# A change to a kernel

A Trainium2 kernel in Tile for eight cores. Each change is traced through the code before it is run; then its result is given, and at the end why.

## The inputs

From the reference program:

~~~python
kernel_name = 'mk_vit_tower_d1_tok_img512_r4_1a7c7f'
~~~

The reference program's inputs, by name, type and shape, before any split over the cores:

~~~text
x: bfloat16 [32, 1, 128, 128]
L0_tok_W1_w: bfloat16 [128, 256]
L0_tok_W1_b: bfloat16 [128]
L0_tok_W1_sw: bfloat16 [128, 256]
L0_tok_W1_sb: bfloat16 [128]
L0_tok_W2_w: bfloat16 [128, 256]
L0_tok_W2_b: bfloat16 [128]
L0_tok_W2_sw: bfloat16 [128, 256]
L0_tok_W2_sb: bfloat16 [128]
L0_tok_W3_w: bfloat16 [128, 128]
L0_tok_W3_b: bfloat16 [128]
L0_tok_eps_in1: bfloat16 [256]
L0_tok_eps_out1: bfloat16 [128]
L0_tok_eps_in2: bfloat16 [256]
L0_tok_eps_out2: bfloat16 [128]
L0_attn_kernel: bfloat16 [24, 128, 64]
L0_attn_head_kernel: bfloat16 [512, 128]
L0_ffn_ln_g: bfloat16 [128]
L0_ffn_ln_b: bfloat16 [128]
L0_ffn_w_r: bfloat16 [8, 128]
L0_ffn_b_r: bfloat16 [8]
L0_ffn_W1: bfloat16 [8, 128, 512]
L0_ffn_b1: bfloat16 [8, 512]
L0_ffn_W2: bfloat16 [8, 512, 128]
L0_ffn_b2: bfloat16 [8, 128]
~~~

## The kernel

This version passes the check below.

~~~python
import math
import numpy as np
import ml_dtypes
import concourse.bass as bass
import concourse.tile as tile
from concourse import mybir
from concourse.libnrt import PhysicalAddress, get_dma_mask_from_physical, logical_to_physical_core_id
ACT = mybir.ActivationFunctionType
ALU = mybir.AluOpType
BF = mybir.dt.bfloat16
F32 = mybir.dt.float32
AX = mybir.AxisListType
EPS = 1e-5
_AXES = ("core_a", "core_b", "hbm")
def input_shard_spec():
    return {"x": (_AXES, None, None, None)}
def _hadamard(n):
    h = np.ones((1, 1))
    while h.shape[0] < n:
        h = np.block([[h, h], [h, -h]])
    return h
def _split(a):
    hi = a.astype(ml_dtypes.bfloat16).astype(np.float64)
    lo = (a - hi).astype(ml_dtypes.bfloat16).astype(np.float64)
    return hi, lo
def _constants():
    H = _hadamard(128)
    hz = H / 16.0
    hz[:, 0] = 0.0
    h8 = H / 8.0
    eye = np.eye(128)
    pos = np.arange(64, dtype=np.float64)[:, None]
    div = np.exp(np.arange(0, 128, 2, dtype=np.float64) * (-math.log(10000.0) / 128))
    ang = pos * div
    pe = np.stack([np.sin(ang), np.cos(ang)], axis=-1).reshape(64, 128)
    pel = np.concatenate(_split(pe @ h8), axis=0)
    j0 = np.full((128, 128), 1.0 / 256.0)
    j0[0, :] = 0.0
    one = np.ones((128, 128))
    one[:, 0] = 0.0
    return [("eye", eye), ("h8", h8), ("hz", hz), ("j0", j0), ("pel", pel), ("one", one)]
def kernel(tc, ins, outs):
    nc = tc.nc
    out = outs[0]
    with (
        tc.tile_pool(name="sb", bufs=1) as sb,
        tc.tile_pool(name="ps", bufs=1, space=bass.MemoryType.PSUM) as pp,
    ):
        off = {}
        group = _constants()
        arr = np.concatenate([a for _, a in group], axis=1).astype(ml_dtypes.bfloat16)
        cst = sb.tile([128, arr.shape[1]], BF, name="cst")
        o = 0
        for n, a in group:
            off[n] = cst[:, o : o + a.shape[1]]
            o += a.shape[1]
        nc.gpsimd.dma_start(out=cst[:], in_=nc.inline_tensor(arr, name="kconst")[:])
        x_sb = sb.tile([128, 512], BF, name="x_sb")
        eps = sb.tile([128, 6], BF, name="eps")
        with nc.allow_non_contiguous_dma(reason="small columns"):
            xap = ins["x"][:, 0, :, :].rearrange("b (pr c iq il) w -> c iq (b pr) (il w)", pr=8, c=2, iq=4, il=2)
            for l in range(2):
                nc.sync.dma_start(out=eps[:, 4 + l : 5 + l], in_=ins[f"L0_tok_eps_out{l + 1}"][:].rearrange("(p o) -> p o", o=1))
            for l in range(2):
                nc.sync.dma_start(out=eps[:, 2 * l : 2 * l + 2], in_=ins[f"L0_tok_eps_in{l + 1}"][:].rearrange("(c p) -> p c", c=2))
            for c in range(2):
                nc.gpsimd.dma_start(out=x_sb[:, 256 * c : 256 * c + 256], in_=xap[c])
        recv = sb.tile([128, 7, 256], BF, name="recv")
        nc.vector.memset(recv[:].bitcast(mybir.dt.uint32), 0)
        with tc.collective(replica_groups=[list(range(8))], shared_outs=[recv[:]], sems=1) as cc:
            outt = _compute(tc, nc, sb, pp, ins, off, x_sb, eps)
            rows = out[:, :, :].rearrange("(r b) l d -> r (b l) d", r=8)
            nc.sync.dma_start(
                out=rows[0].rearrange("(p t) d -> p (t d)", t=2), in_=outt[:].rearrange("p t d -> p (t d)")
            )
            (recv_sem,) = cc.sems
            for arm in tc.SwitchCoreId([mybir.EngineType.Pool], n=512):
                rank = arm.logical % 8
                base = arm.logical - rank
                if rank == 0:
                    cc.wait_entry_barrier(synchronizes=[recv[:]])
                    total = 0
                    for r in range(1, 8):
                        p = logical_to_physical_core_id(base + r, arm.node_id_4, trn_type="TRN2")
                        total += bin(get_dma_mask_from_physical(p, arm.pa.phys)).count("1")
                    cc.wait_inc(recv_sem, total, acquire=[recv[:]])
                else:
                    ph = logical_to_physical_core_id(base, arm.node_id_4, trn_type="TRN2")
                    pa = PhysicalAddress.from_phys(ph, node_id=arm.node_id_4)
                    cc.remote_dma(
                        recv[:, rank - 1, :],
                        outt[:].rearrange("p t d -> p (t d)"),
                        remote_sem=recv_sem,
                        pid=pa.pnc,
                        routing_id=pa.rid,
                        dma_engine_mask=get_dma_mask_from_physical(arm.pa.phys, ph),
                    )
            nc.sync.dma_start(
                out=rows[1:8].rearrange("r (p t) d -> p r (t d)", t=2),
                in_=recv[:],
            )
def _compute(tc, nc, sb, pp, ins, C, x_sb, eps):
    with tc.manual_schedule():
        return _body(tc, nc, sb, pp, ins, C, x_sb, eps)
def _body(tc, nc, sb, pp, ins, off, x_sb, eps):
    def C(n):
        return off[n]
    sw = sb.tile([128, 2, 256], BF, name="sw")
    w = sb.tile([128, 2, 256], BF, name="w")
    bcol = sb.tile([128, 4], BF, name="bcol")
    lncol = sb.tile([128, 3], BF, name="lncol")
    w3 = sb.tile([128, 128], BF, name="w3")
    kern = sb.tile([128, 3, 8, 64], BF, name="kern")
    wo = sb.tile([128, 4, 128], BF, name="wo")
    w1 = sb.tile([128, 8, 512], BF, name="w1")
    w2 = sb.tile([128, 8, 4, 128], BF, name="w2")
    b1row = sb.tile([1, 4096], BF, name="b1row")
    b2 = sb.tile([128, 128], BF, name="b2")
    gtb = sb.tile([128, 2, 128], BF, name="gtb")
    wr = sb.tile([8, 128], BF, name="wr")
    br = sb.tile([1, 8], BF, name="br")
    warm = sb.tile([128, 512], BF, name="warm")
    ones = sb.tile([1, 256], BF, name="ones")
    sy, gp = nc.sync, nc.gpsimd
    def cvec(ap):
        return ap[:].rearrange("(p o) -> p o", o=1)
    def fl(t):
        return t.rearrange("p a b -> p (a b)")
    nc.vector.memset(warm[:].bitcast(mybir.dt.uint32), 0)
    nc.vector.memset(ones[:], 1.0)
    mxb = sb.tile([128, 2, 8], BF, name="mxb")
    neg = sb.tile([128, 128], BF, name="neg")
    nc.vector.memset(b2[:].bitcast(mybir.dt.uint32), 0)
    nc.vector.memset(fl(gtb[:]).bitcast(mybir.dt.uint32), 0)
    epsc = sb.tile([128, 2], F32, name="epsc")
    nc.vector.memset(epsc[:, 0:1], EPS)
    nc.vector.memset(epsc[:, 1:2], EPS * EPS)
    with nc.allow_non_contiguous_dma(reason="small columns"):
        sy.dma_start(out=w[:, 0, :], in_=ins["L0_tok_W1_w"][:, :])
        sy.dma_start(out=sw[:, 0, :], in_=ins["L0_tok_W1_sw"][:, :])
        sy.dma_start(out=w[:, 1, :], in_=ins["L0_tok_W2_w"][:, :])
        sy.dma_start(out=sw[:, 1, :], in_=ins["L0_tok_W2_sw"][:, :])
        gp.dma_start(out=bcol[:, 0:1], in_=cvec(ins["L0_tok_W1_b"]))
        gp.dma_start(out=bcol[:, 1:2], in_=cvec(ins["L0_tok_W2_b"]))
        gp.dma_start(out=bcol[:, 3:4], in_=cvec(ins["L0_tok_W2_sb"]))
        sy.dma_start(out=bcol[:, 2:3], in_=cvec(ins["L0_tok_W1_sb"]))
        sy.dma_start(out=w3[:], in_=ins["L0_tok_W3_w"][:, :])
        kd = ins["L0_attn_kernel"][:, :, :].rearrange("(h a) d k -> a d h k", a=3)
        sy.dma_start(out=kern[:, 0], in_=kd[0])
        sy.dma_start(out=lncol[:, 2:3], in_=cvec(ins["L0_tok_W3_b"]))
        sy.dma_start(out=kern[:, 1], in_=kd[1])
        sy.dma_start(out=wo[:], in_=ins["L0_attn_head_kernel"][:, :].rearrange("(c p) d -> p c d", p=128))
        sy.dma_start(out=kern[:, 2], in_=kd[2])
        sy.dma_start(out=lncol[:, 0:1], in_=cvec(ins["L0_ffn_ln_g"]))
        sy.dma_start(out=lncol[:, 1:2], in_=cvec(ins["L0_ffn_ln_b"]))
        sy.dma_start(out=wr[:], in_=ins["L0_ffn_w_r"][:, :])
        sy.dma_start(out=br[:], in_=ins["L0_ffn_b_r"][:].unsqueeze(0))
        w1d = ins["L0_ffn_W1"][:, :, :].rearrange("e d f -> d e f")
        sy.dma_start(out=b1row[:], in_=ins["L0_ffn_b1"][:, :].rearrange("e f -> (e f)").unsqueeze(0))
        sy.dma_start(out=w1[:, 0:4, :], in_=w1d[:, 0:4, :])
        sy.dma_start(out=w1[:, 4:8, :], in_=w1d[:, 4:8, :])
        w2d = ins["L0_ffn_W2"][:, :, :].rearrange("e (p c) d -> p e c d", c=4)
        sy.dma_start(out=w2[:, 0:4], in_=w2d[:, 0:4])
        sy.dma_start(out=w2[:, 4:8], in_=w2d[:, 4:8])
        gp.dma_start(out=b2[0:8, :], in_=ins["L0_ffn_b2"][:, :])
    ps = pp.tile([128, 8, 512], F32, name="ps")
    hacc = ps[:, 0, :]
    misc = ps[:, 1, :]
    h1 = hacc[:, 0:256]
    order = [2, 3, 4, 5, 6, 7]
    held = {}
    def bank(b=None):
        if b is None:
            b = order[0]
        order.remove(b)
        ap = ps[:, b, :]
        held[id(ap)] = (ap, b)
        return ap
    def done(ap):
        order.append(held.pop(id(ap))[1])
    def act_ev(out_ap, ap, in_ap=None):
        nc.scalar.copy(out_ap, ap if in_ap is None else in_ap)
        done(ap)
    def dve_ev(out_ap, ap, in_ap=None):
        nc.vector.tensor_copy(out_ap, ap if in_ap is None else in_ap)
        done(ap)
    def fill(n, t=None):
        for _ in range(n):
            nc.tensor.matmul(misc if t is None else t, lhsT=warm[:, 0:128], rhs=warm[:], start=True, stop=True)
    mm = nc.tensor.matmul
    xT = sb.tile([128, 2, 256], BF, name="xT")
    atS = sb.tile([128, 2, 4, 128], BF, name="atS")
    bS = sb.tile([128, 2, 4, 128], BF, name="bS")
    w1r = sb.tile([128, 8, 512], BF, name="w1r")
    wrr = sb.tile([128, 8], BF, name="wrr")
    nc.scalar.preload_act_table_set("sqrt_and_others")
    fill(5)
    eabs = sb.tile([128, 6], F32, name="eabs")
    ert = sb.tile([128, 6], F32, name="ert")
    esg = sb.tile([128, 6], F32, name="esg")
    fe = sb.tile([128, 6], F32, name="fe")
    def noise_a(a, b):
        e = eps[:, a:b]
        nc.vector.scalar_tensor_tensor(eabs[:, a:b], e, -1.0, e, op0=ALU.mult, op1=ALU.max)
        nc.scalar.activation(ert[:, a:b], eabs[:, a:b], ACT.Sqrt)
        nc.vector.tensor_scalar(esg[:, a:b], e, 0.0, 2.0, op0=ALU.is_ge, op1=ALU.mult)
    def noise_b(a, b):
        nc.vector.scalar_tensor_tensor(fe[:, a:b], esg[:, a:b], -1.0, ert[:, a:b], op0=ALU.add, op1=ALU.mult)
    xv = x_sb[:].rearrange("p (c il pc j) -> p c pc il j", c=2, il=2, pc=8, j=16)
    def patch(c):
        nc.vector.transpose(out=xT[:, c, :].rearrange("p (bp pc) -> p pc bp", pc=8), in_=xv[:, c])
    noise_a(4, 6)
    noise_b(4, 6)
    dg = sb.tile([128, 2, 128], BF, name="dg")
    for l in range(2):
        nc.vector.tensor_scalar(dg[:, l, :], C("eye"), fe[:, 4 + l : 5 + l], None, op0=ALU.mult)
    noise_a(0, 4)
    nc.scalar.preload_act_table_set("mish")
    patch(0)
    noise_b(0, 4)
    wn = sb.tile([128, 2, 2, 128], BF, name="wn")
    bn = sb.tile([128, 2], F32, name="bn")
    wT = sb.tile([128, 2, 2, 128], BF, name="wT")
    w3T = sb.tile([128, 128], BF, name="w3T")
    def noisy_pe(l):
        wb = bank()
        wtp = wb.bitcast(BF)
        swp = bank()
        for c in range(2):
            nc.tensor.transpose(wtp[:, c * 128 : (c + 1) * 128], w[:, l, c * 128 : (c + 1) * 128], C("eye"))
        for c in range(2):
            mm(swp[:, c * 128 : (c + 1) * 128], lhsT=sw[:, l, c * 128 : (c + 1) * 128], rhs=dg[:, l, :], start=True, stop=True)
        return wb, swp
    def noisy_dve(l, swp):
        for c in range(2):
            cs = slice(c * 128, c * 128 + 128)
            nc.vector.scalar_tensor_tensor(wn[:, l, c, :], swp[:, cs], fe[:, 2 * l + c : 2 * l + c + 1], wT[:, l, c, :], op0=ALU.mult, op1=ALU.add)
        done(swp)
    def noisy_b(l):
        nc.vector.scalar_tensor_tensor(bn[:, l : l + 1], bcol[:, 2 + l : 3 + l], fe[:, 4 + l : 5 + l], bcol[:, l : l + 1], op0=ALU.mult, op1=ALU.add)
    def tok_mm(l):
        g = bank()
        for c in range(2):
            mm(g[:, 0:256], lhsT=wn[:, l, c, :], rhs=xT[:, c, :], start=(c == 0), stop=(c == 1))
        return g
    wb0, swp0 = noisy_pe(0)
    wb1, swp1 = noisy_pe(1)
    dve_ev(fl(wT[:, 0]), wb0, wb0.bitcast(BF)[:, 0:256])
    patch(1)
    noisy_dve(0, swp0)
    dve_ev(fl(wT[:, 1]), wb1, wb1.bitcast(BF)[:, 0:256])
    noisy_b(0)
    noisy_dve(1, swp1)
    gi0 = tok_mm(0)
    mish = sb.tile([128, 256], F32, name="mish")
    nc.scalar.activation(mish[:], gi0[:, 0:256], ACT.Mish, bias=bn[:, 0:1])
    done(gi0)
    nc.scalar.preload_act_table_set("natural_log_exp_and_others")
    w3p = bank()
    mm(w3p[:, 0:128], lhsT=w3[:], rhs=C("h8"), start=True, stop=True)
    gi1 = tok_mm(1)
    for k in range(2):
        mm(h1, lhsT=C("pel"), rhs=C("eye")[:, 64 * k : 64 * k + 64].unsqueeze(1).broadcast_to((128, 4, 64)), start=(k == 0), stop=False, skip_group_check=True)
    dve_ev(w3T[:], w3p, w3p[:, 0:128])
    noisy_b(1)
    act = sb.tile([128, 256], BF, name="act")
    nc.vector.scalar_tensor_tensor(act[:], gi1[:, 0:256], bn[:, 1:2], mish[:], op0=ALU.add, op1=ALU.mult)
    done(gi1)
    nc.gpsimd.tensor_scalar(neg[:], C("eye"), -1.0, None, op0=ALU.mult)
    def qkv(a):
        pq = bank()
        for c in range(4):
            mm(pq[:, c * 128 : (c + 1) * 128], lhsT=kern[:, a, 2 * c : 2 * c + 2, :], rhs=C("hz"), start=True, stop=True)
        return pq, sb.tile([128, 4, 128], BF, name=f"qkvT{a}")
    def pair(L, Rr, par):
        pb_ = bank()
        for c in range(4):
            rs = slice(64 * par, 64 * par + 64)
            mm(pb_[:, c * 128 : (c + 1) * 128], lhsT=L[rs, c, :], rhs=Rr[rs, c, :], start=True, stop=True)
        return pb_
    pq, qT = qkv(0)
    nc.vector.tensor_scalar(fl(qT[:]), pq, 0.125, None, op0=ALU.mult)
    done(pq)
    mm(h1, lhsT=C("h8"), rhs=lncol[:, 2:3].broadcast_to((128, 256)), start=False, stop=False, skip_group_check=True)
    mm(h1, lhsT=w3T[:], rhs=act[:], start=False, stop=True, skip_group_check=True)
    sq1 = sb.tile([128, 256], BF, name="sq1")
    nc.scalar.activation(sq1[:], h1, ACT.Square)
    pk, kT = qkv(1)
    dve_ev(fl(kT[:]), pk)
    vp1 = bank()
    mm(vp1[:, 0:256], lhsT=C("j0"), rhs=sq1[:], start=True, stop=True)
    lnv = sb.tile([128, 256], F32, name="lnv")
    nc.scalar.activation(lnv[:], vp1[:, 0:256], ACT.Ln, bias=epsc[:, 0:1])
    done(vp1)
    rstd = sb.tile([128, 256], F32, name="rstd")
    nc.scalar.activation(rstd[:], lnv[:], ACT.Exp, scale=-0.5)
    pa0 = pair(kT, qT, 0)
    pa1 = pair(kT, qT, 1)
    wob = bank()
    woT_p = wob.bitcast(BF)
    for c in range(4):
        nc.tensor.transpose(woT_p[:, c * 128 : (c + 1) * 128], wo[:, c, :], C("eye"))
    woT = sb.tile([128, 512], BF, name="woT")
    act_ev(fl(atS[:, 1]), pa1)
    nc.vector.tensor_copy(fl(atS[:, 0, 0:2]), pa0[:, 0:256])
    xh = sb.tile([128, 256], BF, name="xh")
    nc.vector.tensor_tensor(xh[:], h1, rstd[:], op=ALU.mult)
    dve_ev(fl(atS[:, 0, 2:4]), pa0, pa0[:, 256:512])
    dve_ev(woT[:], wob, woT_p[:, 0:512])
    t1 = sb.tile([128, 128], BF, name="t1")
    gcol = sb.tile([128, 1], F32, name="gcol")
    nc.gpsimd.tensor_copy(gcol[:], lncol[:, 0:1])
    nc.gpsimd.tensor_scalar(t1[:, 1:128], C("hz")[:, 1:128], gcol[:], None, op0=ALU.mult)
    nc.gpsimd.tensor_copy(t1[:, 0:1], lncol[:, 1:2])
    pvv, vT = qkv(2)
    act_ev(fl(vT[:]), pvv)
    u = sb.tile([128, 8, 256], BF, name="u")
    for p in range(2):
        ts = slice(128 * p, 128 * p + 128)
        for g in range(2):
            pu = bank()
            for q in range(4):
                h = 4 * g + q
                mm(pu[:, q * 128 : (q + 1) * 128], lhsT=atS[:, h % 2, h // 2, :], rhs=xh[:, ts], start=True, stop=True)
            (dve_ev if g == 1 else act_ev)(u[:, 4 * g : 4 * g + 4, ts], pu, pu.rearrange("p (a b) -> p a b", a=4))
    S = []
    def scores(p):
        s = bank()
        S.append(s)
        for hf in range(2):
            im = 2 * p + hf
            mm(
                s[64 * hf : 64 * hf + 64, :], lhsT=xh[:, im * 64 : im * 64 + 64],
                rhs=u[:, :, im * 64 : im * 64 + 64].rearrange("d h t -> d t h"), start=True, stop=True,
            )
    woQ_p = bank()
    for c in range(4):
        mm(woQ_p[:, c * 128 : (c + 1) * 128], lhsT=woT[:, c * 128 : (c + 1) * 128], rhs=C("h8"), start=True, stop=True)
    woQ = sb.tile([128, 4, 128], BF, name="woQ")
    act_ev(fl(woQ[:]), woQ_p)
    scores(0)
    scores(1)
    mx, sm, pr, rs_, rc, pn, pt = ({} for _ in range(7))
    def bch(ap):
        return ap.unsqueeze(1).broadcast_to((128, 64, 8))
    def smax(p):
        with nc.allow_low_precision("the row maximum is rounded to bf16"):
            nc.vector.tensor_reduce(mxb[:, p, :], S[p].rearrange("p (t h) -> p h t", h=8), axis=AX.X, op=ALU.max)
    def ssub(p):
        mm(S[p], lhsT=neg[:], rhs=bch(mxb[:, p, :]), start=False, stop=True, skip_group_check=True)
    def sexp(p):
        pr[p] = sb.tile([128, 64, 8], BF, name=f"pr{p}")
        nc.scalar.activation(fl(pr[p][:]), S[p], ACT.Exp)
        done(S[p])
    def ssum(p):
        rs_[p] = sb.tile([128, 8], F32, name=f"rs{p}")
        nc.vector.tensor_reduce(rs_[p][:], pr[p][:].rearrange("p t h -> p h t"), axis=AX.X, op=ALU.add)
    def srec(p):
        rc[p] = sb.tile([128, 8], BF, name=f"rc{p}")
        with nc.allow_low_precision("softmax weights are rounded to bf16"):
            nc.vector.reciprocal(rc[p][:], rs_[p][:])
    def smul(p):
        pn[p] = sb.tile([128, 64, 8], BF, name=f"pn{p}")
        for g in range(2):
            hs_ = slice(4 * g, 4 * g + 4)
            nc.vector.tensor_tensor(pn[p][:, :, hs_], pr[p][:, :, hs_], rc[p][:, hs_].unsqueeze(1).broadcast_to((128, 64, 4)), op=ALU.mult)
    def strn(p):
        ptb = bank()
        pt_p = ptb.bitcast(BF)
        for h in range(8):
            r0 = 64 * (h % 2)
            nc.tensor.transpose(pt_p[r0 : r0 + 64, (h // 2) * 128 : (h // 2) * 128 + 128], pn[p][:, :, h], C("eye"))
        pt[p] = sb.tile([128, 4, 128], BF, name=f"pt{p}")
        return ptb
    def pt_ev(p, pt_p, ev):
        ev(fl(pt[p][:]), pt_p, pt_p.bitcast(BF)[:, 0:512])
    vS = sb.tile([128, 4, 4, 128], BF, name="vS")
    def values(im, ev):
        pv = bank()
        for par in range(2):
            mm(pv[64 * par : 64 * par + 64, :], lhsT=xh[:, im * 64 : im * 64 + 64], rhs=fl(bS[:, par]), start=True, stop=True)
        ev(fl(vS[:, im]), pv)
    def pv_mm(p):
        for hf in range(2):
            im = 2 * p + hf
            for c in range(4):
                mm(hacc[:, im * 64 : im * 64 + 64], lhsT=vS[:, im, c, :], rhs=pt[p][:, c, hf * 64 : hf * 64 + 64], start=False, stop=(c == 3), skip_group_check=True)
    def fold(e, b=None):
        pw = bank(b)
        mm(pw, lhsT=t1[:], rhs=w1[:, e, :], start=True, stop=True)
        return pw
    def fold_b(e):
        nc.gpsimd.tensor_tensor(w1r[0:1, e, :], w1r[0:1, e, :], b1row[0:1, e * 512 : (e + 1) * 512], op=ALU.add)
    def fold_ev(e, pw, ev):
        ev(w1r[:, e, :], pw)
        fold_b(e)
    smax(0)
    smax(1)
    pb0 = pair(vT, woQ, 0)
    pb1 = pair(vT, woQ, 1)
    act_ev(fl(bS[:, 0]), pb0)
    dve_ev(fl(bS[:, 1]), pb1)
    ssub(0)
    ssub(1)
    sexp(0)
    sexp(1)
    ssum(0)
    ssum(1)
    srec(0)
    srec(1)
    smul(0)
    smul(1)
    for im in range(4):
        values(im, act_ev)
    wrT = sb.tile([128, 8], BF, name="wrT")
    mm(misc[:, 448:456], lhsT=wr[:], rhs=C("eye")[0:8, 0:8], start=True, stop=True)
    f0 = fold(0)
    f1 = fold(1)
    f2 = fold(2)
    act_ev(w1r[:, 0, :], f0)
    q0 = strn(0)
    q1 = strn(1)
    f3 = fold(3, 3)
    f5 = fold(5)
    nc.vector.tensor_copy(wrT[:], misc[:, 448:456])
    pt_ev(0, q0, dve_ev)
    pt_ev(1, q1, dve_ev)
    act_ev(w1r[:, 1, :], f1)
    act_ev(w1r[:, 2, :], f2)
    fold_b(0)
    fold_b(1)
    pv_mm(0)
    pv_mm(1)
    mm(misc[:, 456:464], lhsT=t1[:], rhs=wrT[:], start=True, stop=True)
    f6 = fold(6, 6)
    rb = bank(2)
    mm(rb[:, 0:256], lhsT=C("eye")[0:1, :], rhs=ones[:], start=True, stop=False, skip_group_check=True)
    dve_ev(w1r[:, 3, :], f3)
    nc.vector.tensor_copy(wrr[:], misc[:, 456:464])
    nc.gpsimd.tensor_tensor(wrr[0:1, :], wrr[0:1, :], br[0:1, :], op=ALU.add)
    sq2 = sb.tile([128, 256], BF, name="sq2")
    nc.scalar.activation(sq2[:], h1, ACT.Square)
    for t in range(2):
        mm(misc[:, 480 + t : 481 + t], lhsT=sq2[:].rearrange("d (p t) -> d t p", t=2)[:, t], rhs=C("j0")[:, 1:2], start=True, stop=True)
    fill(3, ps[:, 5, :])
    lnr = sb.tile([128, 4], F32, name="lnr")
    nc.scalar.activation(lnr[:, 0:2], misc[:, 480:482], ACT.Ln, bias=epsc[:, 1:2], scale=1.0 + EPS)
    nc.scalar.activation(lnr[:, 2:4], misc[:, 480:482], ACT.Ln, bias=epsc[:, 0:1])
    rr = sb.tile([128, 4], F32, name="rr")
    nc.scalar.activation(rr[:], lnr[:], ACT.Exp, scale=-0.5)
    nc.scalar.preload_act_table_set("gelu_and_others")
    def perm(ap):
        return ap.rearrange("d (p t) -> d p t", t=2)
    h2f = sb.tile([128, 2, 128], F32, name="h2f")
    h2b = sb.tile([128, 2, 128], BF, name="h2b")
    n2 = sb.tile([128, 2, 128], BF, name="n2")
    nc.vector.tensor_copy(h2f[:].rearrange("d t p -> d p t"), perm(h1))
    nc.gpsimd.tensor_copy(h2b[:], h2f[:])
    nc.gpsimd.tensor_copy(fl(h2f[0:1, :, :]), ones[:])
    fold_b(2)
    dve_ev(w1r[:, 6, :], f6)
    fold_b(3)
    dr = sb.tile([128, 2, 128], BF, name="dr")
    for t in range(2):
        nc.vector.tensor_scalar(dr[:, t, :], C("eye"), rr[:, t : t + 1], None, op0=ALU.mult)
        mm(rb[:, t * 128 : t * 128 + 128], lhsT=C("one"), rhs=dr[:, t, :], start=False, stop=True, skip_group_check=True)
    mm(hacc, lhsT=t1[:], rhs=w1[:, 4, :], start=True, stop=True)
    held[id(hacc)] = (hacc, 0)
    fold_ev(5, f5, act_ev)
    nc.vector.tensor_tensor(fl(n2[:]), fl(h2f[:]), rb[:, 0:256], op=ALU.mult)
    done(rb)
    r1c = sb.tile([128, 2], F32, name="r1c")
    nc.vector.tensor_scalar(r1c[:], rr[:, 2:4], 0.5, 0.5, op0=ALU.mult, op1=ALU.add)
    hs = {}
    def mm1(e):
        b = 2 + 2 * (e % 2)
        hp = ps[:, b : b + 2, :].rearrange("p a (c t) -> p (a c) t", c=2)
        for c in range(4):
            mm(hp[:, c, :], lhsT=w1r[:, e, :].rearrange("p (f c) -> p c f", c=4)[:, c], rhs=fl(n2[:]), start=True, stop=True)
        h = sb.tile([128, 4, 2, 128], BF, name="hid", tag="hid", bufs=3)
        if e < 7:
            nc.scalar.activation(h[:].rearrange("p c t b -> p (c t b)"), fl(hp), ACT.Gelu)
        else:
            for t in range(2):
                nc.scalar.activation(h[:, :, t, :], hp.rearrange("p c (t b) -> p c t b", t=2)[:, :, t, :], ACT.Gelu)
        hs[e] = h
    for t in range(2):
        mm(misc[:, 448 + 8 * t : 456 + 8 * t], lhsT=n2[:, t, :], rhs=wrr[:], start=True, stop=True)
    mm1(0)
    lg = sb.tile([128, 2, 8], F32, name="lg")
    nc.vector.tensor_copy(fl(lg[:]), misc[:, 448:464])
    v8 = sb.tile([128, 2, 8], F32, name="v8")
    for t in range(2):
        nc.vector.max(v8[:, t, :], lg[:, t, :])
    df = sb.tile([128, 2], F32, name="df")
    nc.vector.tensor_tensor(df[:], v8[:, :, 0], v8[:, :, 1], op=ALU.subtract)
    th = sb.tile([128, 2], F32, name="th")
    nc.scalar.activation(th[:], df[:], ACT.Tanh, scale=0.5)
    f7 = fold(7, 7)
    mm1(1)
    for t in range(2):
        mm(misc[:, t * 160 : t * 160 + 128], lhsT=h2b[:, t, :], rhs=C("h8"), start=True, stop=True)
        mm(misc[:, t * 160 + 128 : t * 160 + 129], lhsT=h2b[:, t, :], rhs=C("eye")[:, 0:1], start=True, stop=True)
    ge0 = sb.tile([128, 2, 8], F32, name="ge0")
    ge1 = sb.tile([128, 2, 8], F32, name="ge1")
    def bc(ap):
        return ap.unsqueeze(2).broadcast_to((128, 2, 8))
    nc.vector.tensor_tensor(ge0[:], lg[:], bc(v8[:, :, 0]), op=ALU.is_ge)
    nc.vector.tensor_tensor(ge1[:], lg[:], bc(v8[:, :, 1]), op=ALU.is_ge)
    fold_ev(4, hacc, dve_ev)
    fold_b(6)
    mu = sb.tile([128, 2], F32, name="mu")
    acc = sb.tile([128, 2, 128], F32, name="acc")
    g1 = sb.tile([128, 2], F32, name="g1")
    gt = sb.tile([128, 2, 8], F32, name="gt")
    nc.vector.tensor_scalar(g1[:], th[:], -0.5, 0.5, op0=ALU.mult, op1=ALU.add)
    nc.vector.tensor_tensor(ge0[:], ge0[:], bc(th[:]), op=ALU.mult)
    nc.vector.tensor_tensor(ge0[:], ge0[:], bc(g1[:]), op=ALU.add)
    nc.vector.tensor_tensor(gt[:], ge0[:], ge1[:], op=ALU.mult)
    fold_ev(7, f7, dve_ev)
    for t in range(2):
        nc.vector.scalar_tensor_tensor(mu[:, t : t + 1], misc[:, t * 160 + 128 : t * 160 + 129], -1.0 / 16.0, rr[:, 2 + t : 3 + t], op0=ALU.mult, op1=ALU.mult)
    for t in range(2):
        nc.vector.tensor_scalar(acc[:, t, :], misc[:, t * 160 : t * 160 + 128], r1c[:, t : t + 1], mu[:, t : t + 1], op0=ALU.mult, op1=ALU.add)
    gT = sb.tile([128, 2, 128], BF, name="gT")
    gTp = misc[:, 256:384]
    outt = sb.tile([128, 2, 128], BF, name="outt")
    def mm2(e):
        yp = [ps[:, (0, 6, 7)[e % 3] if e < 7 or t == 0 else 2, t * 128 : t * 128 + 128] for t in range(2)]
        for t in range(2):
            for c in range(4):
                mm(yp[t], lhsT=hs[e][:, c, t, :], rhs=w2[:, e, c, :], start=(c == 0), stop=(c == 3))
        return yp
    def comb(e, yp):
        dst = outt if e == 7 else acc
        for t in range(2):
            nc.vector.scalar_tensor_tensor(dst[:, t, :], yp[t], gt[:, t, e : e + 1], acc[:, t, :], op0=ALU.mult, op1=ALU.add)
    for e in range(8):
        if e + 2 < 8:
            mm1(e + 2)
        yp = mm2(e)
        comb(e, yp)
        if e == 0:
            nc.vector.tensor_copy(gtb[:, :, 0:8], gt[:])
        if e == 2:
            for t in range(2):
                nc.tensor.transpose(gTp.bitcast(BF)[:, t * 128 : (t + 1) * 128], gtb[:, t, :], C("eye"))
            nc.vector.tensor_copy(fl(gT[:]), gTp.bitcast(BF))
        if e == 3:
            for t in range(2):
                mm(misc[:, t * 128 : (t + 1) * 128], lhsT=gT[:, t, :], rhs=b2[:], start=True, stop=True)
            nc.vector.tensor_tensor(fl(acc[:]), fl(acc[:]), misc[:, 0:256], op=ALU.add)
    return outt
~~~

## The check

Each version is built for the chip and then run in the instruction-level simulator with its race detector on. The run must end, and the outputs must be finite and agree with the reference within bounds. A version can fail by a data race, a semaphore race, a deadlock, NaN or inf, wrong values, a read of memory that it has not written, or a refusal by the build. The simulator fills memory that was never written with NaN and refuses most reads of bytes that still belong to an earlier tile. Tile gives a tile its slot at its first write; tiles of one tag take their slots in the order in which the code first writes them, while other ready work may be reordered; a deadlock over slots is found when the kernel is built.

## Change 1, to the kernel above

~~~diff
--- before.py
+++ after.py
@@ -65,8 +65,7 @@
                 nc.sync.dma_start(out=eps[:, 2 * l : 2 * l + 2], in_=ins[f"L0_tok_eps_in{l + 1}"][:].rearrange("(c p) -> p c", c=2))
             for c in range(2):
                 nc.gpsimd.dma_start(out=x_sb[:, 256 * c : 256 * c + 256], in_=xap[c])
-        recv = sb.tile([128, 7, 256], BF, name="recv")
-        nc.vector.memset(recv[:].bitcast(mybir.dt.uint32), 0)
+        recv = nc.dram_tensor("recvd", (7, 128, 256), BF)
         with tc.collective(replica_groups=[list(range(8))], shared_outs=[recv[:]], sems=1) as cc:
             outt = _compute(tc, nc, sb, pp, ins, off, x_sb, eps)
             rows = out[:, :, :].rearrange("(r b) l d -> r (b l) d", r=8)
@@ -88,7 +87,7 @@
                     ph = logical_to_physical_core_id(base, arm.node_id_4, trn_type="TRN2")
                     pa = PhysicalAddress.from_phys(ph, node_id=arm.node_id_4)
                     cc.remote_dma(
-                        recv[:, rank - 1, :],
+                        recv[rank - 1],
                         outt[:].rearrange("p t d -> p (t d)"),
                         remote_sem=recv_sem,
                         pid=pa.pnc,
@@ -96,7 +95,7 @@
                         dma_engine_mask=get_dma_mask_from_physical(arm.pa.phys, ph),
                     )
             nc.sync.dma_start(
-                out=rows[1:8].rearrange("r (p t) d -> p r (t d)", t=2),
+                out=rows[1:8].rearrange("r (p t) d -> r p (t d)", t=2),
                 in_=recv[:],
             )
 def _compute(tc, nc, sb, pp, ins, C, x_sb, eps):
~~~

### Trace

1. Hunk 1 removes the SBUF tile `recv` of [128, 7, 256] and its `nc.vector.memset(recv[:].bitcast(mybir.dt.uint32), 0)`, and names instead a DRAM tensor `recvd` of (7, 128, 256) BF. Hunk 2 changes the remote destination from `recv[:, rank - 1, :]` to `recv[rank - 1]`. Hunk 3 changes the output view from `p r (t d)` to `r p (t d)`. No PSUM bank or semaphore is edited.

2. Shapes first. `rows` splits `out` by `r=8`. One rank holds 4 images of 64 tokens, so 256 rows of 128. `rows[1:8].rearrange("r (p t) d -> r p (t d)", t=2)` is (7, 128, 256), which equals the shape of `recv[:]`. `recv[rank - 1]` is [128, 256], matching `outt` flattened to [128, 256]. Rank 1 lands in slab 0, rank 4 in slab 3, rank 7 in slab 6, and slab k goes to `rows[k + 1]`. The indices agree with the old layout.

3. Is a DRAM destination legal for a remote DMA, and a DRAM source for the last store? The Trainium skill's page on debugging hangs speaks of a remote DMA into HBM, so the hardware has that form. The last store becomes DRAM to DRAM from SP, a plain copy with no cast. Its slowest dimension is 7 on both sides as written. The descriptor count is small: even 7 × 128 rows of 512 bytes are far under 65,535. Whether `tc.collective` accepts a raw DRAM tensor in `shared_outs` is not shown in the printed lines; that stays a build risk.

4. Ordering on rank 0. `cc.wait_entry_barrier(synchronizes=[recv[:]])` and `cc.wait_inc(recv_sem, total, acquire=[recv[:]])` still name the buffer under the new object. `total` sums mask bits over r = 1 to 7, and each sender uses the mask of the same physical pair, so the count is unchanged by the move. The final store reads `recv[:]`, which the acquire covers. Removing the memset also removes the write that the entry barrier had to put ahead of the arrivals. With no local writer left, no local write can race with an arriving slab. Rank 0's seven slabs are all written before the read.

5. What of the other ranks? The store `in_=recv[:]` stands after the `for arm in tc.SwitchCoreId(...)` loop, at the indentation of the collective body, so every core issues it. Who writes `recvd` on ranks 1 to 7 before that read?
 - Rank 1: the arm's only transfer goes to the core derived from `base`, which is rank 0. No arm targets rank 1.
 - Rank 4: the same; its slab 3 is written on rank 0, and its own seven slabs have no writer.
 - Rank 7: the same, with slab 6 on rank 0.
 In the old version the memset supplied those bytes: each of these cores copied zeros into its `rows[1:8]`.

6. Could something else fill them? `nc.dram_tensor("recvd", (7, 128, 256), BF)` carries no data, unlike `nc.inline_tensor(arr, name="kconst")`. No other printed line names `recvd`. Could each core share one copy of it with rank 0? Even if a pair of cores saw one buffer, only rank 0 executes `wait_inc`, so a second reader would lack the acquire; and with seven senders across the chip the remaining cores would still have no writer. The stated simulator rule fills unwritten memory with NaN. So 7 × 128 × 256 unwritten elements are read on each of seven cores and sent to that core's `out`.

7. Remaining places. `outt` is written by `comb(7, yp)` and is read both by the local store into `rows[0]` and by the remote DMA; neither access changed. The SBUF footprint falls by 7 × 256 × 2 = 3,584 bytes per partition, so space is no concern. VectorE loses one memset at the start; the next memsets write `warm` and `ones`, which did not depend on it. The crossbar hazard between transposes and remote writes does not arise, since the printed transposes are on TensorE and VectorE.

8. Weighing: rank 0's path holds together in indices, count and acquire. On ranks 1 to 7 the unconditional store reads `recvd` with no writer on any schedule, because the deleted memset was the only initialiser. The forecast is a read of never-written memory at the final store, showing as NaN in those cores' `out`. What could spare the version is a check that ignores internal DRAM contents and those cores' rows. A refusal of the DRAM buffer by the build comes next in likelihood.

Verdict before the run: it reads memory that it has not written, or goes out of bounds (chance of passing: 27 in 100).

### Result

The version produced NaN or inf.

~~~text
concourse.bass_interp.WorkerFailure: Worker process crashed during simulation: 3 (exit code 1), 6 (exit code 1), 7 (exit code 1)
Worker 3 raised bass_rust.NonfiniteError: recvd has 229376 nan elements, 100%
(The other workers' errors are in this exception's `raised`, and on stderr.)
~~~

## Trying a fix

Step 5 found this fault. The 229376 NaN elements are 7 × 128 × 256, all of `recvd`, and workers 3, 6 and 7 are receivers of nothing. The deleted memset must be replaced by a local zero fill ahead of the collective, since those cores' `rows[1:8]` must stay finite.

~~~diff
--- before.py
+++ after.py
@@ -67,4 +67,6 @@
                 nc.gpsimd.dma_start(out=x_sb[:, 256 * c : 256 * c + 256], in_=xap[c])
         recv = nc.dram_tensor("recvd", (7, 128, 256), BF)
+        zero = nc.inline_tensor(np.zeros((7, 128, 256), dtype=ml_dtypes.bfloat16), name="kzero")
+        nc.sync.dma_start(out=recv[:], in_=zero[:])
         with tc.collective(replica_groups=[list(range(8))], shared_outs=[recv[:]], sems=1) as cc:
             outt = _compute(tc, nc, sb, pp, ins, off, x_sb, eps)
~~~

Every core now writes all 229376 elements before its final store reads them, and SBUF use does not grow. On rank 0 the fill must land before the remote slabs; `shared_outs=[recv[:]]` names the same buffer, as it did for the memset. The risk is that the barrier or Tile does not order a DMA write to this raw DRAM tensor, which would show as a race. That risk is moderate. Chance of passing: 77 in 100.

The patched version passed the check.

The pass confirms that `recvd` as the DRAM receive buffer builds and runs once every core fills it first, and the forecast race did not appear; the patched version was not run on a chip. The patch cures the fault for the check and keeps all three hunks. It gives up no part of the change, but adds a 458,752-byte zero constant and one fill from SP per core.

## Why change 1 failed

The rule comes from the check's text: memory never written holds NaN. Before the change, the `nc.vector.memset` over `recv[:]` ran on each core and protected the store after the arms.

The kernel as printed and the patched version both store zeros in `rows[1:8]` on the other cores and agree with the reference, so those rows appear not to count.

On a chip (not run), those cores would copy leftover HBM bytes into such rows while rank 0's result stands, so only the checker objects.

The trace in hindsight. The cause is right. Step 5 decided it; step 6 drew the NaN.

Step 6 is false in "only rank 0 executes `wait_inc`" as far as the call is taken to run: it executes nothing and only declares a count. The join pads the other arms to the largest total, so the final store waits on those cores too. That wait is for the core's own padded count and does not order the store after the slabs arriving on rank 0, so the step's conclusion about a second reader stands.

Step 8's "showing as NaN in those cores' `out`" is off: the message names `recvd`.

Recounted and sound: 3,584 bytes. Step 3's doubt whether the collective accepts a DRAM buffer rested on unseen builder code; the simulation started, and the patched version passed with that buffer, which settles it.

To carry over. When the local fill of a gather's receive buffer goes, whether the buffer is in SBUF or in DRAM, list every core that reads it after the arms and find a writer on each, not only on the receiving core.
